# A change to a kernel

A Trainium2 kernel in raw Bass. Each change is traced through the code before it is run; then its result is given, and at the end why.

## The inputs

From the reference program:

~~~python
kernel_name = 'mk_decoder_preln_d2_seqx_r8_765c23'
~~~

The reference program's inputs, by name, type and shape:

~~~text
x: float32 [16, 64, 128]
ctx_1024: float32 [16, 64, 128]
fside_BxSx4_0: float32 [16, 64, 4]
L0_attn_Wr: float32 [1024, 128]
L0_attn_br: float32 [1024]
L0_attn_Wk: float32 [1024, 128]
L0_attn_bk: float32 [1024]
L0_attn_Wv: float32 [1024, 128]
L0_attn_bv: float32 [1024]
L0_attn_Wo: float32 [128, 1024]
L0_attn_bo: float32 [128]
L0_attn_time_decay: float32 [1024]
L0_attn_U: float32 [1024]
L0_xattn_Wq: float32 [1024, 128]
L0_xattn_bq: float32 [1024]
L0_xattn_Wk: float32 [1024, 128]
L0_xattn_bk: float32 [1024]
L0_xattn_Wv: float32 [1024, 128]
L0_xattn_bv: float32 [1024]
L0_xattn_Wo: float32 [128, 1024]
L0_xattn_bo: float32 [128]
L0_xattn_Wg: float32 [16, 8]
L0_xattn_bg: float32 [16]
L0_ffn_w_gate: float32 [384, 128]
L0_ffn_w_up: float32 [384, 128]
L0_ffn_w_down: float32 [128, 384]
L1_attn_W_qkv: float32 [128, 384]
L1_attn_b_qkv: float32 [384]
L1_xattn_Wq: float32 [128, 16, 8]
L1_xattn_Wk: float32 [128, 16, 8]
L1_xattn_Wv: float32 [128, 16, 8]
L1_xattn_Wo: float32 [16, 8, 128]
L1_ffn_rhs: float32 [128, 128]
~~~

## The kernel

This version passes the check below. Parts that the changes do not touch are left out, as marked.

~~~python
import math
from contextlib import ExitStack
import numpy as np
import concourse.bass as bass
from concourse import mybir
F32 = mybir.dt.float32
BF16 = mybir.dt.bfloat16
ALU = mybir.AluOpType
ACT = mybir.ActivationFunctionType
AX = mybir.AxisListType
P = 128
B, S, D = 16, 64, 128
TOK = B * S
HALF = TOK // 2
TILES = TOK // P
H = 16
NCH = 8
HID = 3
BLK = 32
LN_EPS = 1e-5
MAGIC = 12582912.0
QMAX16 = 32767.0
TWO_PI_HI = 6.28125
TWO_PI_LO = 2.0 * math.pi - 6.28125
PI_IN = 3.141592
CONST_COLS = dict(ident=128, mean=128, t_rem=64, scan_mask=512, head_mask=8, half_mask=2, q_delta=16, pick=135, j_mask=8, phase=1, low=1, high=1,
                  turn=1)
PAR_COLS = dict(br=8, bk=8, bv=8, td=8, u=8, bo=1, xbq=8, xbk=8, xbv=8, xbo=1, bg=2, wg=16, abq=1, abk=1, abv=16,
                box_n=128)
def offsets(cols):
    at, found = 0, {}
    for name, n in cols.items():
        found[name] = (at, at + n)
        at += n
    return found, at
CONST_AT, CONST_N = offsets(CONST_COLS)
PAR_AT, PAR_N = offsets(PAR_COLS)
class Semaphores:
    pass
def build_program(nc, xT, ctxT, boxes, rkvo, par_in, const_in, xw_in, ffn_in, l1_in, out, g_scratch):
    with ExitStack() as ctx:
        def sb(name, shape, dt=F32):
            return ctx.enter_context(nc.sbuf_tensor(name, shape, dt))
        def sem(name):
            return ctx.enter_context(nc.semaphore(name))
        pA, pB, pC, pD = (ctx.enter_context(nc.psum_tensor(n, [P, 1024], F32)) for n in ("pA", "pB", "pC", "pD"))
        x = sb("x", [P, TOK])
        xn = sb("xn", [P, TOK])
        xc = sb("xc", [P, TOK])
        sq = sb("sq", [P, TOK])
        logg = sb("logg", [P, TILES, H * S])
        const = sb("const", [P, CONST_N])
        par = sb("par", [P, PAR_N])
        xw = sb("xw", [P, 4 * 1024])
# ... lines 55 to 57 left out
        der = sb("der", [P, 40])
# ... lines 59 to 62 left out
        def c(name):
            a, b = CONST_AT[name]
            return const[:, a:b]
        def p(name, i=None, n=1):
            a, b = PAR_AT[name]
            return par[:, a:b] if i is None else par[:, bass.ds(a + i, n)]
        ident, mean_w = c("ident"), c("mean")
        def carver(arena):
            at = [0]
            def carve(n):
                at[0] += n
                assert at[0] <= arena.shape[1], at[0]
                return arena[:, at[0] - n:at[0]]
            return carve
        cg = carver(arena_a)
        feat = cg(4096)
        turns = cg(4096)
        g_sb = cg(8192)
        raw_m = g_sb[:, 0:2048]
        box_m = cg(1024)
# ... lines 83 to 86 left out
        w_o = [cb(128) for _ in range(2)]
# ... lines 88 to 94 left out
        sum_ev = [cb(HALF) for _ in range(2)]
        y_sb = [cb(HALF) for _ in range(2)]
        ca = carver(arena_a)
        ctx_b = [ca(P) for _ in range(2)]
        q_x = [ca(NCH * P).rearrange("p (c t) -> p c t", c=NCH) for _ in range(2)]
        k_bd = [ca(NCH * 2 * P).rearrange("p (c s t) -> p c s t", c=NCH, s=2) for _ in range(2)]
        v_bd = [[ca(NCH * 130).rearrange("p (c s d) -> p c s d", c=NCH, s=2) for _ in range(2)] for _ in range(2)]
        s_x = [ca(1024) for _ in range(2)]
        pt_x = [ca(1024).rearrange("p (c t) -> p c t", c=NCH) for _ in range(2)]
        on_x = [ca(1024) for _ in range(2)]
        ot_x = [ca(1024).rearrange("p (c t) -> p c t", c=NCH) for _ in range(2)]
# ... lines 106 to 139 left out
        s.par_in = sem("par_in")
# ... lines 141 to 143 left out
        s.xw_in = sem("xw_in")
# ... lines 145 to 148 left out
        s.wo_in0 = sem("wo_in0")
        s.wo_in1 = sem("wo_in1")
        s.g_out = sem("g_out")
        s.g_in = sem("g_in")
        s.ctx_in0 = sem("ctx_in0")
        s.ctx_in1 = sem("ctx_in1")
        s.out_out = sem("out_out")
        s.consts_set = sem("consts_set")
        s.par_set = sem("par_set")
        s.bd_zero = sem("bd_zero")
# ... lines 159 to 173 left out
        s.g_psum = sem("g_psum")
        s.g_relu = sem("g_relu")
        s.g_log = sem("g_log")
# ... lines 177 to 179 left out
        s.ln_var = sem("ln_var")
        s.ln_ln = sem("ln_ln")
        s.ln_rstd = sem("ln_rstd")
# ... lines 183 to 204 left out
        s.y_done = sem("y_done")
        s.o_acc = sem("o_acc")
        s.x1_done = sem("x1_done")
        s.bo2_psum = sem("bo2_psum")
        s.bo2_done = sem("bo2_done")
        s.q_psum = sem("q_psum")
        s.q_done = sem("q_done")
        s.kx_psum = sem("kx_psum")
        s.kx_done = sem("kx_done")
        s.vx_psum = sem("vx_psum")
# ... lines 215 to 228 left out
        s.ones_set = sem("ones_set")
# ... lines 230 to 288 left out
        wo_in = [s.wo_in0, s.wo_in1]
        ctx_in = [s.ctx_in0, s.ctx_in1]
# ... lines 291 to 293 left out
        def var_bank(n, h):
            return half(pC if n == 2 else pB, h)
        def half(t, h):
            return t[:, h * HALF:(h + 1) * HALF]
        def heads(t, n=H):
            return t.rearrange("p (h k) -> p h k", h=n)
        def cols(t, n):
            return t.unsqueeze(2).to_broadcast([t.shape[0], t.shape[1], n])
        def rows(t, n):
            return t.unsqueeze(1).to_broadcast([t.shape[0], n, t.shape[1]])
        def o_place(cc):
            return (pD, 130 * cc) if cc < 3 else (pD, 512 + 130 * (cc - 3)) if cc < 6 else (pB, 512 + 130 * (cc - 6))
        block = ctx.enter_context(nc.Block())
        def run_steps(eng, step):
            step(0, 0, True, True, False, False)
            step(1, 1, True, True, True, False)
            with eng.Fori(2, TILES - 3, 2) as t:
                step(t, 0, True, True, True, True)
                step(t + 1, 1, True, True, True, True)
            step(TILES - 2, 0, True, True, True, True)
            step(TILES - 1, 1, False, True, True, True)
            step(TILES, 0, False, False, True, True)
            step(TILES + 1, 1, False, False, False, True)
        def run_tiles(eng, step):
            step(0, 0, False, True)
            with eng.Fori(1, TILES - 2, 2) as t:
                step(t, 1, True, True)
                step(t + 1, 0, True, True)
            step(TILES - 1, 1, True, False)
        def run_chunks(eng, step):
            for n in range(4):
                step(n, n // 2, n % 2, n // 2 % 2, True, n > 0, n)
            with eng.Fori(2, NCH - 1, 2) as ch:
                for j in range(4):
                    step(2 * ch + j, ch + j // 2, j % 2, j // 2 % 2, True, True, 99)
            step(2 * NCH, NCH, 0, 0, False, True, 99)
        @block.sync
        def _(sp):
            for h in range(2):
                sp.dma_start(half(x, h), half(xT, h)).then_inc(s.x_in[h], 16)
            sp.dma_start(const[:], const_in).then_inc(s.const_in, 16)
            sp.dma_start(par[:], par_in).then_inc(s.par_in, 16)
            for i in range(4):
                sp.dma_start(raw_m[32 * i:32 * i + 32, :], boxes[i % 2].partition_broadcast(32)).then_inc(s.boxes_in, 16)
            for j in range(2):
                sp.dma_start(w_rkv[j], rkvo[j, :, 0:384]).then_inc(w_in[j], 16)
                sp.dma_start(w_o[j], rkvo[j, :, 384:512]).then_inc(wo_in[j], 16)
            sp.dma_start(xw[:], xw_in).then_inc(s.xw_in, 16)
            sp.dma_start(ffn_w[:], ffn_in).then_inc(s.ffn_in, 16)
            sp.dma_start(l1w[:], l1_in).then_inc(s.l1_in, 16)
            def weights_rkv(ch, j):
                sp.wait_ge(s.r_psum, 2 * (ch + j) - 2)
                sp.dma_start(w_rkv[j], rkvo[bass.ds(ch + j, 1), :, 0:384].rearrange("o p n -> p (o n)")).then_inc(w_in[j], 16)
            def weights_o(ch, j):
                sp.wait_ge(s.o_acc, 2 * (ch + j) - 2)
                sp.dma_start(w_o[j], rkvo[bass.ds(ch + j, 1), :, 384:512].rearrange("o p n -> p (o n)")).then_inc(wo_in[j], 16)
            weights_rkv(2, 0)
            weights_rkv(2, 1)
            weights_o(2, 0)
            for hd in range(H):
                if hd % 8 == 0:
                    sp.wait_ge(s.g_log, hd // 4 + 2)
                sp.dma_start(g_scratch.rearrange("(b o q) (h m) -> h q (b o) m", o=4, q=16, m=S)[hd],
                             g_sb[16 * (hd % 8):16 * (hd % 8) + 16, 4096 * (hd // 8):4096 * (hd // 8) + 4096]
                             .rearrange("p (k m) -> p k m", m=S)).then_inc(s.g_out, 16)
            weights_o(2, 1)
            with sp.Fori(4, NCH - 1, 2) as ch:
                for j in range(2):
                    weights_rkv(ch, j)
                    weights_o(ch, j)
            sp.wait_ge(s.g_out, 16 * 16)
            sp.dma_start(logg[:], g_scratch.rearrange("(t p) k -> p t k", p=P)).then_inc(s.g_in, 16)
            sp.wait_ge(s.g_log, 4)
            for j in range(2):
                sp.dma_start(ctx_b[j], ctxT[:, j * P:(j + 1) * P]).then_inc(ctx_in[j], 16)
            with sp.Fori(2, TILES - 1, 2) as t:
                for j in range(2):
                    sp.wait_ge(s.vx_psum, t + j - 1)
                    sp.dma_start(ctx_b[j], ctxT[:, bass.ds((t + j) * P, P)]).then_inc(ctx_in[j], 16)
            sp.wait_ge(s.a_vp, TILES)
            for j in range(2):
                sp.dma_start(xb1[j], ctxT[:, j * P:(j + 1) * P]).then_inc(ctx1_in[j], 16)
            with sp.Fori(2, TILES - 1, 2) as t:
                for j in range(2):
                    sp.wait_ge(s.a_vp, TILES + t + j - 1)
                    sp.dma_start(xb1[j], ctxT[:, bass.ds((t + j) * P, P)]).then_inc(ctx1_in[j], 16)
            for h in range(2):
                sp.wait_ge(s.t_y, h + 1)
# ... lines 382 to 385 left out
        def _(pe):
            def mm(o, l, r, start=True, stop=True, **kw):
                return nc.tensor.matmul(o, l, r, start=start, stop=stop, **kw)
            def ln_mean(n, h):
                mm(half(pA, h), mean_w, half(x, h)).then_inc(s.ln_mean, 1)
            def ln_var(n, h):
                pe.wait_ge(s.ln_sq, 2 * n + h + 1)
                mm(var_bank(n, h), mean_w, half(sq, h)).then_inc(s.ln_var, 1)
            pe.wait_ge(s.const_in, 16)
            for h in range(2):
                pe.wait_ge(s.x_in[h], 16)
                ln_mean(0, h)
            for h in range(2):
                ln_var(0, h)
            def box_product(first, end):
                pe.wait_ge(s.gw_set, 1)
                for n in range(first, end):
                    cc, j = n // 8, n % 8
                    if n in (0, 4):
                        pe.wait_ge(s.box_sin, 1 + n // 4)
                    if n >= 2:
                        pe.wait_ge(s.g_relu, n - 1)
                    mm(half(pD, n % 2), turns[:, cc * P:(cc + 1) * P], feat[:, j * HALF:(j + 1) * HALF])\
                        .then_inc(s.g_psum, 1)
            def rwkv(n, ch, h, u, front, back, n_static):
                if front:
                    if h == 0:
                        pe.wait_ge(w_in[u], 16 * (n_static // 4 + 1) if n_static < 99 else 8 * (ch - u) + 16)
                    if n_static < 2:
                        pe.wait_ge(s.mix_done, 3 * h + 3)
                    else:
                        pe.wait_ge(s.z_done, n - 1)
                        pe.wait_ge(s.eu_done, n - 1)
                    mm(half(pA, h), w_rkv[u][:, 128:256], half(x_mix[1], h)).then_inc(s.k_psum, 1)
                    if n_static >= 2:
                        pe.wait_ge(s.euv_done, n - 1)
                    mm(half(pB, h), w_rkv[u][:, 256:384], half(x_mix[2], h)).then_inc(s.v_psum, 1)
                    if n_static >= 2:
                        pe.wait_ge(s.er_done, n - 1)
                    mm(half(pC, h), w_rkv[u][:, 0:128], half(x_mix[0], h)).then_inc(s.r_psum, 1)
                if n_static == 1:
                    box_product(0, 10)
                if n_static == 2:
                    box_product(10, 16)
                    pe.wait_ge(s.g_relu, 16)
                    for i in range(2):
                        mm(half(pD, i), ident, half(x, i), stop=False, skip_group_check=True)
                if n_static >= 2:
                    if h == 0:
                        pe.wait_ge(wo_in[1 - u], 16 * ((n_static - 2) // 4 + 1) if n_static < 99 else 8 * (ch + u))
                    pe.wait_ge(s.y_done, n - 1)
                    mm(half(pD, h), w_o[1 - u], y_sb[h], start=False, stop=False, skip_group_check=True)\
                        .then_inc(s.o_acc, 1)
            run_chunks(pe, rwkv)
            pe.wait_ge(s.xw_in, 16)
            wq, wk, wv, wo = (xw[:, 1024 * i:1024 * (i + 1)] for i in range(4))
            pe.wait_ge(s.er_done, 2 * NCH)
            for cc in range(NCH):
                last = mm(pC[:, 0:1], wo[:, cc * P:(cc + 1) * P], p("xbv", cc), start=cc == 0, stop=cc == NCH - 1)
            last.then_inc(s.bo2_psum, 1)
            pe.wait_ge(s.x1_done, 1)
            pe.wait_ge(s.z_done, 2 * NCH)
            pe.wait_ge(s.eu_done, 2 * NCH)
            ln_mean(1, 0)
            pe.wait_ge(s.y_done, 2 * NCH)
            mm(half(pD, 1), w_o[1], y_sb[1], start=False, stop=False, skip_group_check=True).then_inc(s.o_acc, 1)
            def x_q(t):
                for cc in range(NCH):
                    last = mm(pA[:, cc * P:(cc + 1) * P], wq[:, cc * P:(cc + 1) * P], xn[:, bass.ds(t * P, P)])
                last.then_inc(s.q_psum, 1)
            def x_k(t, u):
                pe.wait_ge(ctx_in[u], 8 * t + 16 - 8 * u)
                for cc in range(NCH):
                    last = mm(pC[:, cc * P:(cc + 1) * P], wk[:, cc * P:(cc + 1) * P], ctx_b[u])
                last.then_inc(s.kx_psum, 1)
            def x_v(t, u):
                pe.wait_ge(s.kx_done, 2 * t + 2)
                for sl in range(2):
                    last = mm(half(pC, sl), ctx_b[u], wv[:, 512 * sl:512 * sl + 512])
                last.then_inc(s.vx_psum, 1)
            def x_out_transposed(t, u):
                pe.wait_ge(s.on_done, t + 1)
                for cc in range(NCH):
                    last = nc.tensor.transpose(pB[:, cc * P:(cc + 1) * P], on_x[u][:, cc * P:(cc + 1) * P], ident)
                last.then_inc(s.to_psum, 1)
            def x_wo(t, u):
                pe.wait_ge(s.ot_done, t + 1)
                for cc in range(NCH):
                    last = mm(pD[:, 0:P], wo[:, cc * P:(cc + 1) * P], ot_x[u][:, cc, :], start=cc == 0, stop=cc == NCH - 1)
                last.then_inc(s.wo_psum, 1)
            def xattn(t, u, prev, nxt):
                pe.wait_ge(s.q_done, 2 * t + 2)
                pe.wait_ge(s.kx_done, 2 * t + 2)
                for cc in range(NCH):
                    for b in range(2):
# ... lines 481 to 515 left out
                        last = mm(bank[64 * b:64 * b + 64, at:at + 130], pt_x[u][:, cc, 64 * b:64 * b + 64],
                                  v_bd[u][b][:, cc, :, :])
                last.then_inc(s.o_psum, 1)
            pe.wait_ge(s.bo2_done, 1)
            x_k(0, 0)
            pe.wait_ge(s.x1_done, 2)
            ln_mean(1, 1)
            pe.wait_ge(s.euv_done, 2 * NCH)
            ln_var(1, 0)
            x_v(0, 0)
            ln_var(1, 1)
            pe.wait_ge(s.ln_xc, 4)
            pe.wait_ge(s.ln_done, 3)
            x_q(0)
# ... lines 530 to 539 left out
            def spread_max(n):
                pe.wait_ge(s.f_amax, n + 1)
                mm(pD[:, 512:640], mean_w, f_diag).then_inc(s.f_bc, 1)
# ... lines 543 to 680 left out
        def _(act):
            def ln_square(n, h):
                act.wait_ge(s.ln_xc, 2 * n + h + 1)
                nc.scalar.activation(half(sq, h), half(xc, h), ACT.Square).then_inc(s.ln_sq, 1)
            def ln_rstd(n, h):
                act.wait_ge(s.ln_var, 2 * n + h + 1)
                nc.scalar.activation(half(sq, h), var_bank(n, h), ACT.Ln, bias=eps[:]).then_inc(s.ln_ln, 1)
                act.wait_ge(s.ln_ln, 2 * n + h + 1)
                nc.scalar.activation(half(sq, h), half(sq, h), ACT.Exp, scale=-0.5).then_inc(s.ln_rstd, 1)
            def layer_norm(n):
                for h in range(2):
                    ln_square(n, h)
                for h in range(2):
                    ln_rstd(n, h)
            TABLES = "natural_log_exp_and_others"
# ... lines 696 to 704 left out
            def side(t, h):
                return t[:, 2048 * h:2048 * h + 2048]
# ... lines 707 to 717 left out
            for h in range(2):
                act.wait_ge(s.box_b1, h + 1)
                nc.scalar.activation(side(feat[0:64], h), side(feat[0:64], h), ACT.Ln).then_inc(s.box_ln, 1)
                act.wait_ge(s.box_ln, h + 1)
                act.wait_ge(s.box_wh, 1)
                nc.scalar.activation(side(turns, h), side(feat, h), ACT.Identity, scale=100.0 / (2 * math.pi),
                                     bias=c("turn")).then_inc(s.box_t, 1)
                act.wait_ge(s.box_t, h + 1)
                nc.scalar.activation(side(feat, h), side(feat, h), ACT.Copy, scale=100.0).then_inc(s.box_f, 1)
            for h in range(2):
                act.wait_ge(s.box_cl, h + 1)
                nc.scalar.activation(side(feat, h), side(feat, h), ACT.Sin, bias=c("phase")).then_inc(s.box_sin, 1)
            nc.scalar.preload_act_table_set(TABLES)
            act.wait_ge(s.par_set, 5)
            def rwkv(n, ch, h, u, front, back, n_static):
                if front:
                    n1 = n + 1 if isinstance(n, int) else act.to_reg(n + 1)
                    act.wait_ge(s.par_in, 16)
                    act.wait_ge(s.z_done, n1)
                    if n_static >= 2:
                        act.wait_ge(s.sume_done, n - 1)
                    nc.scalar.activation(e_sh[h][:, 1:HALF + 1], z_sb[h], ACT.Exp, bias=p("bk", ch)).then_inc(s.e_done, 1)
                    act.wait_ge(s.par_set, 5)
                    act.wait_ge(s.k_psum, n1)
                    if n_static >= 2:
                        act.wait_ge(s.euv_done, n - 1)
                        act.wait_ge(s.b_done, n - 1)
                    nc.scalar.activation(eu[h], half(pA, h), ACT.Exp, bias=der[:, bass.ds(8 + ch, 1)])\
                        .then_inc(s.eu_done, 1)
                if back:
                    act.wait_ge(s.d_done, n)
                    nc.scalar.activation(er[1 - h], er[1 - h], ACT.Ln).then_inc(s.d_log, 1)
                    act.wait_ge(s.d_log, n)
                    nc.scalar.activation(er[1 - h], er[1 - h], ACT.Exp, scale=-1.0).then_inc(s.d_inv, 1)
                if front:
                    act.wait_ge(s.par_set, 5)
                    act.wait_ge(s.r_psum, n1)
                    if n_static >= 2:
                        act.wait_ge(s.y_done, n - 1)
                    nc.scalar.activation(er[h], half(pC, h), ACT.Exp, bias=der[:, bass.ds(16 + ch, 1)], scale=-1.0)\
                        .then_inc(s.er_done, 1)
                if n_static < 3:
                    for k in ((0, 1, 2, 3), (4, 5, 6, 7, 8, 9), (10, 11, 12, 13, 14, 15))[n_static]:
                        act.wait_ge(s.g_psum, k + 1)
                        nc.scalar.activation(g_sb[:, k * HALF:(k + 1) * HALF], half(pD, k % 2), ACT.Relu,
                                             bias=der[:, 26 + k // 8:27 + k // 8]).then_inc(s.g_relu, 1)
                if n_static in (2, 3):
                    for k in ((0,), (1, 2, 3))[n_static - 2]:
                        quarter = g_sb[:, 2048 * k:2048 * k + 2048]
                        act.wait_ge(s.g_relu, 4 * k + 4)
                        nc.scalar.activation(quarter, quarter, ACT.Ln, bias=der[:, 28:29]).then_inc(s.g_log, 1)
            run_chunks(act, rwkv)
            def x_values(t, u):
                act.wait_ge(s.vx_psum, t + 1)
                for b in range(2):
                    for sl in range(2):
                        nc.scalar.activation(v_bd[u][b][64 * sl:64 * sl + 64, :, sl, 0:64],
                                             pC[64 * b:64 * b + 64, 512 * sl:512 * sl + 512]
                                             .rearrange("p (c d) -> p c d", c=NCH), ACT.Copy).then_inc(s.vx_done, 1)
            def x_out(t, u):
                act.wait_ge(s.to_psum, t + 1)
                nc.scalar.activation(ot_x[u].rearrange("p c t -> p (c t)"), pB[:, :], ACT.Copy).then_inc(s.ot_done, 1)
            def xattn(t, u, prev, nxt):
                if prev:
                    x_out(t - 1, 1 - u)
                act.wait_ge(s.t_psum, t + 1)
                nc.scalar.activation(pt_x[u].rearrange("p c t -> p (c t)"), pB[:, :], ACT.Exp).then_inc(s.pt_done, 1)
                if nxt:
                    if prev:
                        act.wait_ge(s.o_psum, t)
                    x_values(t + 1, 1 - u)
            ln_square(1, 0)
            ln_square(1, 1)
            ln_rstd(1, 0)
            act.wait_ge(s.bd_zero, 8)
            x_values(0, 0)
            ln_rstd(1, 1)
            run_tiles(act, xattn)
            act.wait_ge(s.w_tr, 1)
            nc.scalar.activation(ffn_wT[:, 0:1024], pC[:, :], ACT.Copy)
            nc.scalar.activation(ffn_wT[:, 1024:1152], pA[:, 512:640], ACT.Copy).then_inc(s.w_done, 1)
            ln_square(2, 0)
            ln_rstd(2, 0)
# ... lines 801 to 816 left out
                def values(t, u, static_n):
                    n = base + t
                    act.wait_ge(s.a_ones, 12)
                    act.wait_ge(s.a_vp, n + 1)
                    if static_n is None or static_n >= 2:
                        act.wait_ge(s.a_o, n - 1)
                    for b in range(2):
                        for sl in range(2):
                            nc.scalar.activation(v1[u][b][64 * sl:64 * sl + 64, :, sl, 0:8],
                                                 pC[64 * b:64 * b + 64, 0:P].rearrange("p (c s d) -> p c s d", c=8, s=2)
                                                 [:, :, sl, :], ACT.Copy).then_inc(s.a_v, 1)
# ... lines 828 to 867 left out
        def _(pool):
# ... lines 869 to 879 left out
            n_wh = small_n[64:128, 0:64].rearrange("p (b o) -> p b o", b=B).unsqueeze(3).to_broadcast([64, B, 4, S])
            pool.wait_ge(s.consts_set, 2)
            pool.wait_ge(s.box_wh_ln, 2)
            g.tensor_tensor(f4[64:128], n_wh, m_wh, ALU.subtract).then_inc(s.box_wh, 1)
            def rwkv(n, ch, h, u, front, back, n_static):
                if not front:
                    return
                pool.wait_ge(s.eu_clip, n + 1)
                pool.wait_ge(s.sume_done, n + 1)
                g.tensor_tensor(sum_e[h], sum_e[h], eu[h], ALU.add).then_inc(s.b_done, 1)
                pool.wait_ge(s.euv_done, n + 1)
                pool.wait_ge(s.sumev_done, n + 1)
                g.tensor_tensor(sum_ev[h], sum_ev[h], euv[h], ALU.add).then_inc(s.a_done, 1)
            run_chunks(pool, rwkv)
            pool.wait_ge(s.g_out, 16 * 16)
            for u in range(2):
                g.memset(k_bd[u].rearrange("p c s t -> p (c s t)"), 0.0).then_inc(s.ones_set, 1)
                for b in range(2):
                    g.memset(v_bd[u][b].rearrange("p c s d -> p (c s d)"), 0.0).then_inc(s.ones_set, 1)
            pool.wait_ge(s.ones_set, 6)
            for u in range(2):
                for b in range(2):
                    for sl in range(2):
                        g.memset(v_bd[u][b][64 * sl:64 * sl + 64, :, sl, 64:65], 1.0).then_inc(s.bd_zero, 1)
            pool.wait_ge(s.bd_zero, 8)
            w3 = ffn_w[:].rearrange("p (k i) -> p k i", i=BLK)
            t3 = wq_t.rearrange("p (k i) -> p k i", i=BLK)
            pool.wait_ge(s.w_s, 1)
            g.tensor_tensor(t3, w3, cols(wq_r, BLK), ALU.mult).then_inc(s.w_n, 1)
            pool.wait_ge(s.w_n, 1)
            g.tensor_scalar(wq_t, wq_t, MAGIC, MAGIC, ALU.add, ALU.subtract).then_inc(s.w_r, 1)
            pool.wait_ge(s.w_r, 1)
            g.tensor_scalar(wq_t, wq_t, 7.0, -8.0, ALU.min, ALU.max).then_inc(s.w_c, 1)
            pool.wait_ge(s.w_c, 1)
            g.tensor_tensor(t3, t3, cols(wq_s, BLK), ALU.mult).then_inc(s.w_q, 1)
            pool.wait_ge(s.x3_done, 2)
            for u in range(2):
                for b in range(2):
                    g.memset(v1[u][b].rearrange("p c s d -> p (c s d)"), 0.0).then_inc(s.a_ones, 1)
            pool.wait_ge(s.a_ones, 4)
            for u in range(2):
                for b in range(2):
# ... lines 922 to 924 left out
            def copy_tile(t, u, static):
                if static and t == 1:
                    pool.wait_ge(s.ln_done, 8)
                if not static or t >= 2:
                    pool.wait_ge(s.a_vp, t - 1)
                g.tensor_copy(xb1[u], xn[:, bass.ds(t * P, P)]).then_inc(s.xb_done, 1)
            def step(t, u, nxt, now, prev, prev2):
                if nxt:
                    copy_tile(t + 1, 1 - u, isinstance(t, int))
                if prev:
                    pool.wait_ge(s.a_on, t)
                    if not isinstance(t, int) or t >= 3:
                        pool.wait_ge(s.a_to, t - 2)
                    g.tensor_tensor(om1[1 - u], on1[1 - u].rearrange("p (h d) -> p d h", d=8).unsqueeze(2)
                                    .to_broadcast([P, 8, 8, H]),
                                    c("j_mask").unsqueeze(1).unsqueeze(3).to_broadcast([P, 8, 8, H]), ALU.mult)\
                        .then_inc(s.a_om, 1)
# ... lines 942 to 945 left out
        def _(dve):
            v_ = nc.vector
            linked = [0]
            def link(ins):
                linked[0] += 1
                ins.then_inc(s.dve_step, 1)
                dve.wait_ge(s.dve_step, linked[0])
            def ln_centre(n, h):
                dve.wait_ge(s.ln_mean, 2 * n + h + 1)
                v_.tensor_tensor(half(xc, h), half(x, h), half(pA, h), ALU.subtract).then_inc(s.ln_xc, 1)
            def ln_scale(n, h):
                dve.wait_ge(s.ln_rstd, 2 * n + h + 1)
                o, a, b = half(xn, h), half(xc, h), half(sq, h)
                if n == 0:
                    o, a, b = (xnp[:, 8 * h:8 * h + 8, 1:S + 1], *(t.rearrange("p (b s) -> p b s", s=S) for t in (a, b)))
                v_.tensor_tensor(o, a, b, ALU.mult).then_inc(s.ln_done, 1)
            def layer_norm(n):
                for h in range(2):
                    ln_centre(n, h)
                for h in range(2):
                    ln_scale(n, h)
# ... lines 967 to 1003 left out
            def side(t, h):
                return t[:, 2048 * h:2048 * h + 2048]
            for h in range(2):
                dve.wait_ge(s.box_abs, h + 1)
                v_.tensor_scalar(side(feat[0:64], h), side(feat[0:64], h), 0.001, None, ALU.max).then_inc(s.box_b1, 1)
            v_.tensor_scalar(der[:, 0:8], p("td"), 0.0, -1.0, ALU.max, ALU.mult).then_inc(s.par_set, 1)
            v_.tensor_tensor(der[:, 8:16], p("u"), p("bk"), ALU.add).then_inc(s.par_set, 1)
            v_.tensor_scalar(der[:, 16:24], p("br"), -1.0, None, ALU.mult).then_inc(s.par_set, 1)
            v_.tensor_scalar(der[:, 26:28], p("bg"), -1e-6, None, ALU.add).then_inc(s.par_set, 1)
            dve.wait_ge(s.const_in, 16)
            v_.tensor_copy(ident16[:], ident).then_inc(s.par_set, 1)
            for h in range(2):
# ... lines 1016 to 1025 left out
            t_rem = rows(c("t_rem"), 8)
            def rwkv(n, ch, h, u, front, back, n_static):
                if front:
                    dve.wait_ge(s.k_psum, n + 1)
                    if n_static >= 2:
                        dve.wait_ge(s.e_done, n - 1)
                    v_.scalar_tensor_tensor(z_sb[h].rearrange("p (b s) -> p b s", b=8), t_rem, der[:, bass.ds(ch, 1)],
                                            half(pA, h).rearrange("p (b s) -> p b s", b=8), ALU.mult, ALU.add)\
                        .then_inc(s.z_done, 1)
                if back:
                    dve.wait_ge(s.er_done, n)
                    v_.tensor_scalar(er[1 - h], er[1 - h], 2.0 ** 43, None, ALU.min).then_inc(s.er_clip, 1)
                    dve.wait_ge(s.b_done, n)
                    dve.wait_ge(s.er_clip, n)
                    v_.scalar_tensor_tensor(er[1 - h], er[1 - h], 1.0, sum_e[1 - h], ALU.add, ALU.mult)\
                        .then_inc(s.d_done, 1)
                    if not front:
                        dve.wait_ge(s.o_acc, 2 * NCH - 1)
                        v_.tensor_scalar(half(x, 0), half(pD, 0), p("bo"), None, ALU.add).then_inc(s.x1_done, 1)
                if front:
                    dve.wait_ge(s.e_done, n + 1)
                    e = e_sh[h][:, 1:HALF + 1]
                    v_.tensor_scalar(e, e, math.exp(-20.0), math.exp(10.0), ALU.max, ALU.min).then_inc(s.e_clip, 1)
                    dve.wait_ge(s.v_psum, n + 1)
                    dve.wait_ge(s.e_clip, n + 1)
                    v_.scalar_tensor_tensor(ev_sh[h][:, 1:HALF + 1], half(pB, h), p("bv", ch), e, ALU.add, ALU.mult)\
                        .then_inc(s.ev_done, 1)
                    v_.tensor_tensor_scan(sum_e[h], e_sh[h][:, 0:HALF], c("scan_mask"), 0.0, ALU.add, ALU.mult)\
                        .then_inc(s.sume_done, 1)
                    dve.wait_ge(s.ev_done, n + 1)
                    if n_static >= 2:
                        dve.wait_ge(s.a_done, n - 1)
                    dve.wait_ge(s.eu_done, n + 1)
                    v_.tensor_scalar(eu[h], eu[h], math.exp(-20.0), math.exp(10.0), ALU.max, ALU.min).then_inc(s.eu_clip, 1)
                    dve.wait_ge(s.eu_clip, n + 1)
                    v_.scalar_tensor_tensor(euv[h], half(pB, h), p("bv", ch), eu[h], ALU.add, ALU.mult)\
                        .then_inc(s.euv_done, 1)
                    v_.tensor_tensor_scan(sum_ev[h], ev_sh[h][:, 0:HALF], c("scan_mask"), 0.0, ALU.add, ALU.mult)\
                        .then_inc(s.sumev_done, 1)
                if back:
                    dve.wait_ge(s.d_inv, n)
                    dve.wait_ge(s.a_done, n)
                    if n_static >= 3:
                        dve.wait_ge(s.o_acc, n - 2)
                    v_.tensor_tensor(y_sb[1 - h], sum_ev[1 - h], er[1 - h], ALU.mult).then_inc(s.y_done, 1)
            run_chunks(dve, rwkv)
            dve.wait_ge(s.bo2_psum, 1)
            v_.tensor_scalar(der[:, 24:25], pC[:, 0:1], p("xbo"), None, ALU.add).then_inc(s.bo2_done, 1)
            dve.wait_ge(s.x1_done, 1)
            ln_centre(1, 0)
            dve.wait_ge(s.o_acc, 2 * NCH)
            v_.tensor_scalar(half(x, 1), half(pD, 1), p("bo"), None, ALU.add).then_inc(s.x1_done, 1)
            def x_queries(t, u):
                dve.wait_ge(s.q_psum, t + 1)
                for k in range(2):
                    v_.tensor_tensor(q_x[u][:, 4 * k:4 * k + 4, :], half(pA, k).rearrange("p (c t) -> p c t", c=4),
                                     cols(p("xbq")[:, 4 * k:4 * k + 4], P), ALU.add).then_inc(s.q_done, 1)
            def x_keys(t, u):
                dve.wait_ge(s.kx_psum, t + 1)
                for sl in range(2):
                    r = slice(64 * sl, 64 * sl + 64)
                    v_.tensor_tensor(k_bd[u][r, :, sl, :], pC[r, :].rearrange("p (c t) -> p c t", c=NCH),
                                     cols(p("xbk"), P)[r], ALU.add).then_inc(s.kx_done, 1)
# ... lines 1089 to 1102 left out
            def x_residual(t):
                dve.wait_ge(s.wo_psum, t + 1)
                xs = x[:, bass.ds(t * P, P)]
                v_.scalar_tensor_tensor(xs, pD[:, 0:P], der[:, 24:25], xs, ALU.add, ALU.add).then_inc(s.x2_done, 1)
            def xattn(t, u, prev, nxt):
# ... lines 1108 to 1117 left out
                v_.tensor_tensor(heads(s_x[u]), heads(s_x[u]), cols(mx, S), ALU.subtract).then_inc(s.s_done, 1)
                if nxt:
                    x_keys(t + 1, 1 - u)
                if prev:
                    x_residual(t - 1)
                if nxt:
                    x_queries(t + 1, 1 - u)
            dve.wait_ge(s.bd_zero, 8)
            x_keys(0, 0)
            dve.wait_ge(s.x1_done, 2)
            ln_centre(1, 1)
            ln_scale(1, 0)
            ln_scale(1, 1)
            x_queries(0, 0)
            dve.wait_ge(s.bo2_done, 1)
            dve.wait_ge(s.g_in, 16)
            dve.wait_ge(s.ffn_in, 16)
            link(v_.tensor_reduce(wq_s, ffn_w[:].rearrange("p (k i) -> p k i", i=BLK), axis=AX.X, op=ALU.max,
                                  apply_absolute_value=True))
# ... lines 1137 to 1146 left out
            def amax(src, column=0):
                return v_.tensor_reduce(small[:, column:column + 1], src, axis=AX.X, op=ALU.max, apply_absolute_value=True)
# ... lines 1149 to 1173 left out
            def piece_maxima(src, done):
                for j in range(2 * HID):
                    dve.wait_ge(s.h_done, done + j + 1)
                    last = amax(src[:, j * HALF:(j + 1) * HALF], j)
                link(last)
# ... lines 1179 to 1288 left out
            def tiles4(t, h):
                return half(t, h).rearrange("p (t d) -> p t d", d=D)
# ... lines 1291 to 1317 left out
def constants():
    q = np.arange(P)
    found = dict(
        ident=np.eye(P),
        mean=np.full((P, P), 1.0 / D),
        t_rem=np.tile(S - 1.0 - np.arange(S), (P, 1)),
        scan_mask=np.tile(np.arange(HALF) % S != 0, (P, 1)),
# ... lines 1325 to 1335 left out
def kernel(**inputs):
# ... lines 1337 to 1339 left out
    def chunked(v):
        return v.reshape(-1, P).T
# ... lines 1342 to 1347 left out
    par = dict(
# ... lines 1349 to 1351 left out
        xbo=a["L0_xattn_bo"][:, None],
# ... lines 1353 to 1355 left out
        abv=np.tile(a["L1_attn_b_qkv"][2 * P:].reshape(H, 8).T, (16, 1)),
# ... lines 1357 to 1360 left out
    wv = a["L0_xattn_Wv"].T.reshape(D, 8, 2, 64).transpose(0, 2, 1, 3).reshape(D, 1024)
    wo = a["L0_xattn_Wo"].T.reshape(NCH, P, D).transpose(1, 0, 2).reshape(P, 1024)
    xw = np.concatenate([a["L0_xattn_Wq"].T, a["L0_xattn_Wk"].T, wv, wo], axis=1)
# ... lines 1364 to 1373 left out
    args = [nc.dram_tensor(k, v.shape, F32, kind="ExternalInput").ap() for k, v in arrays.items()]
    out = nc.dram_tensor("out", (TOK, D), F32, kind="ExternalOutput").ap()
    g_scratch = nc.dram_tensor("g_scratch", (TOK, 1024), F32, kind="Internal").ap()
# ... lines 1377 to 1380 left out
~~~

## The check

Each version is built for the chip and then run in the instruction-level simulator with its race detector on. The run must end, and the outputs must be finite and agree with the reference within bounds. A version can fail by a data race, a semaphore race, a deadlock, NaN or inf, wrong values, a read of memory that it has not written, or a refusal by the build. The simulator fills memory that was never written with NaN and refuses most reads of bytes that still belong to an earlier tile. The race detector takes semaphore waits and drains, with what follows from them, as order. Queue order serves between TensorE's matmuls and transposes, except in the row-tile case below; on another engine it does not order a compute instruction's write after an earlier compute instruction's read, whatever the distance. It also counts as data races, when nothing orders them, two engines on one PSUM bank and 32-partition quadrant, reads included; two matmuls from different row tiles of one tiling mode into one bank and quadrant; and two Pool instructions in which different Q7 cores both read or both write the same 16 partitions, the cores being counted from each operand's start partition. A wait on an engine's compute instruction covers its earlier compute instructions. Most reads of SBUF or PSUM bytes last written under another tensor's name are refused, padding included.

## Change 1, to the kernel above

~~~diff
--- before.py
+++ after.py
@@ -45,6 +45,8 @@
             return ctx.enter_context(nc.semaphore(name))
         pA, pB, pC, pD = (ctx.enter_context(nc.psum_tensor(n, [P, 1024], F32)) for n in ("pA", "pB", "pC", "pD"))
         x = sb("x", [P, TOK])
+        ctx_tiles = [sb(f"ctx_tile{j}", [P, P]) for j in range(2)]
+        ctx_b = [t[:] for t in ctx_tiles]
         xn = sb("xn", [P, TOK])
         xc = sb("xc", [P, TOK])
         sq = sb("sq", [P, TOK])
@@ -76,7 +78,7 @@
             return carve
         cg = carver(arena_a)
         feat = cg(4096)
-        turns = cg(4096)
+        turns = cg(4160)
         g_sb = cg(8192)
         raw_m = g_sb[:, 0:2048]
         box_m = cg(1024)
@@ -95,10 +97,9 @@
         sum_ev = [cb(HALF) for _ in range(2)]
         y_sb = [cb(HALF) for _ in range(2)]
         ca = carver(arena_a)
-        ctx_b = [ca(P) for _ in range(2)]
-        q_x = [ca(NCH * P).rearrange("p (c t) -> p c t", c=NCH) for _ in range(2)]
         k_bd = [ca(NCH * 2 * P).rearrange("p (c s t) -> p c s t", c=NCH, s=2) for _ in range(2)]
         v_bd = [[ca(NCH * 130).rearrange("p (c s d) -> p c s d", c=NCH, s=2) for _ in range(2)] for _ in range(2)]
+        q_x = [ca(NCH * P).rearrange("p (c t) -> p c t", c=NCH) for _ in range(2)]
         s_x = [ca(1024) for _ in range(2)]
         pt_x = [ca(1024).rearrange("p (c t) -> p c t", c=NCH) for _ in range(2)]
         on_x = [ca(1024) for _ in range(2)]
@@ -149,6 +150,7 @@
         s.wo_in0 = sem("wo_in0")
         s.wo_in1 = sem("wo_in1")
         s.g_out = sem("g_out")
+        s.g_in0 = sem("g_in0")
         s.g_in = sem("g_in")
         s.ctx_in0 = sem("ctx_in0")
         s.ctx_in1 = sem("ctx_in1")
@@ -339,6 +341,8 @@
                 sp.dma_start(w_rkv[j], rkvo[j, :, 0:384]).then_inc(w_in[j], 16)
                 sp.dma_start(w_o[j], rkvo[j, :, 384:512]).then_inc(wo_in[j], 16)
             sp.dma_start(xw[:], xw_in).then_inc(s.xw_in, 16)
+            for j in range(2):
+                sp.dma_start(ctx_b[j], ctxT[:, j * P:(j + 1) * P]).then_inc(ctx_in[j], 16)
             sp.dma_start(ffn_w[:], ffn_in).then_inc(s.ffn_in, 16)
             sp.dma_start(l1w[:], l1_in).then_inc(s.l1_in, 16)
             def weights_rkv(ch, j):
@@ -347,25 +351,20 @@
             def weights_o(ch, j):
                 sp.wait_ge(s.o_acc, 2 * (ch + j) - 2)
                 sp.dma_start(w_o[j], rkvo[bass.ds(ch + j, 1), :, 384:512].rearrange("o p n -> p (o n)")).then_inc(wo_in[j], 16)
-            weights_rkv(2, 0)
-            weights_rkv(2, 1)
-            weights_o(2, 0)
+            with sp.Fori(2, NCH - 1, 2) as ch:
+                for j in range(2):
+                    weights_rkv(ch, j)
+                    weights_o(ch, j)
             for hd in range(H):
                 if hd % 8 == 0:
-                    sp.wait_ge(s.g_log, hd // 4 + 2)
+                    sp.wait_ge(s.g_log, 5 + hd)
                 sp.dma_start(g_scratch.rearrange("(b o q) (h m) -> h q (b o) m", o=4, q=16, m=S)[hd],
                              g_sb[16 * (hd % 8):16 * (hd % 8) + 16, 4096 * (hd // 8):4096 * (hd // 8) + 4096]
                              .rearrange("p (k m) -> p k m", m=S)).then_inc(s.g_out, 16)
-            weights_o(2, 1)
-            with sp.Fori(4, NCH - 1, 2) as ch:
-                for j in range(2):
-                    weights_rkv(ch, j)
-                    weights_o(ch, j)
             sp.wait_ge(s.g_out, 16 * 16)
-            sp.dma_start(logg[:], g_scratch.rearrange("(t p) k -> p t k", p=P)).then_inc(s.g_in, 16)
-            sp.wait_ge(s.g_log, 4)
-            for j in range(2):
-                sp.dma_start(ctx_b[j], ctxT[:, j * P:(j + 1) * P]).then_inc(ctx_in[j], 16)
+            by_tile = g_scratch.rearrange("(t p) k -> p t k", p=P)
+            sp.dma_start(logg[:, 0:1], by_tile[:, 0:1]).then_inc(s.g_in0, 16)
+            sp.dma_start(logg[:, 1:TILES], by_tile[:, 1:TILES]).then_inc(s.g_in, 16)
             with sp.Fori(2, TILES - 1, 2) as t:
                 for j in range(2):
                     sp.wait_ge(s.vx_psum, t + j - 1)
@@ -397,6 +396,26 @@
                 ln_mean(0, h)
             for h in range(2):
                 ln_var(0, h)
+            pe.wait_ge(s.xw_in, 16)
+            pe.wait_ge(s.par_in, 16)
+            wq, wk, wv, wo = (xw[:, 1024 * i:1024 * (i + 1)] for i in range(4))
+            for cc in range(NCH):
+                last = mm(pC[:, 0:1], wo[:, cc * P:(cc + 1) * P], p("xbv", cc), start=cc == 0, stop=cc == NCH - 1)
+            last.then_inc(s.bo2_psum, 1)
+            def x_q(t):
+                for cc in range(NCH):
+                    last = mm(pA[:, cc * P:(cc + 1) * P], wq[:, cc * P:(cc + 1) * P], xn[:, bass.ds(t * P, P)])
+                last.then_inc(s.q_psum, 1)
+            def x_k(t, u):
+                pe.wait_ge(ctx_in[u], 8 * t + 16 - 8 * u)
+                for cc in range(NCH):
+                    last = mm(pC[:, cc * P:(cc + 1) * P], wk[:, cc * P:(cc + 1) * P], ctx_b[u])
+                last.then_inc(s.kx_psum, 1)
+            def x_v(t, u):
+                pe.wait_ge(s.kx_done, 2 * t + 2)
+                for sl in range(2):
+                    last = mm(half(pC, sl), ctx_b[u], wv[:, 512 * sl:512 * sl + 512])
+                last.then_inc(s.vx_psum, 1)
             def box_product(first, end):
                 pe.wait_ge(s.gw_set, 1)
                 for n in range(first, end):
@@ -422,47 +441,38 @@
                     mm(half(pB, h), w_rkv[u][:, 256:384], half(x_mix[2], h)).then_inc(s.v_psum, 1)
                     if n_static >= 2:
                         pe.wait_ge(s.er_done, n - 1)
+                    if n_static == 0:
+                        pe.wait_ge(s.bo2_done, 1)
                     mm(half(pC, h), w_rkv[u][:, 0:128], half(x_mix[0], h)).then_inc(s.r_psum, 1)
                 if n_static == 1:
-                    box_product(0, 10)
+                    box_product(0, 6)
                 if n_static == 2:
+                    box_product(6, 10)
+                if n_static == 3:
                     box_product(10, 16)
                     pe.wait_ge(s.g_relu, 16)
                     for i in range(2):
                         mm(half(pD, i), ident, half(x, i), stop=False, skip_group_check=True)
-                if n_static >= 2:
+                if n_static == 3:
+                    pe.wait_ge(wo_in[0], 16)
+                    pe.wait_ge(s.y_done, 1)
+                    mm(half(pD, 0), w_o[0], y_sb[0], start=False, stop=False, skip_group_check=True)\
+                        .then_inc(s.o_acc, 1)
+                if n_static >= 3:
                     if h == 0:
                         pe.wait_ge(wo_in[1 - u], 16 * ((n_static - 2) // 4 + 1) if n_static < 99 else 8 * (ch + u))
                     pe.wait_ge(s.y_done, n - 1)
                     mm(half(pD, h), w_o[1 - u], y_sb[h], start=False, stop=False, skip_group_check=True)\
                         .then_inc(s.o_acc, 1)
             run_chunks(pe, rwkv)
-            pe.wait_ge(s.xw_in, 16)
-            wq, wk, wv, wo = (xw[:, 1024 * i:1024 * (i + 1)] for i in range(4))
             pe.wait_ge(s.er_done, 2 * NCH)
-            for cc in range(NCH):
-                last = mm(pC[:, 0:1], wo[:, cc * P:(cc + 1) * P], p("xbv", cc), start=cc == 0, stop=cc == NCH - 1)
-            last.then_inc(s.bo2_psum, 1)
+            x_k(0, 0)
             pe.wait_ge(s.x1_done, 1)
             pe.wait_ge(s.z_done, 2 * NCH)
             pe.wait_ge(s.eu_done, 2 * NCH)
             ln_mean(1, 0)
             pe.wait_ge(s.y_done, 2 * NCH)
             mm(half(pD, 1), w_o[1], y_sb[1], start=False, stop=False, skip_group_check=True).then_inc(s.o_acc, 1)
-            def x_q(t):
-                for cc in range(NCH):
-                    last = mm(pA[:, cc * P:(cc + 1) * P], wq[:, cc * P:(cc + 1) * P], xn[:, bass.ds(t * P, P)])
-                last.then_inc(s.q_psum, 1)
-            def x_k(t, u):
-                pe.wait_ge(ctx_in[u], 8 * t + 16 - 8 * u)
-                for cc in range(NCH):
-                    last = mm(pC[:, cc * P:(cc + 1) * P], wk[:, cc * P:(cc + 1) * P], ctx_b[u])
-                last.then_inc(s.kx_psum, 1)
-            def x_v(t, u):
-                pe.wait_ge(s.kx_done, 2 * t + 2)
-                for sl in range(2):
-                    last = mm(half(pC, sl), ctx_b[u], wv[:, 512 * sl:512 * sl + 512])
-                last.then_inc(s.vx_psum, 1)
             def x_out_transposed(t, u):
                 pe.wait_ge(s.on_done, t + 1)
                 for cc in range(NCH):
@@ -516,14 +526,12 @@
                         last = mm(bank[64 * b:64 * b + 64, at:at + 130], pt_x[u][:, cc, 64 * b:64 * b + 64],
                                   v_bd[u][b][:, cc, :, :])
                 last.then_inc(s.o_psum, 1)
-            pe.wait_ge(s.bo2_done, 1)
-            x_k(0, 0)
             pe.wait_ge(s.x1_done, 2)
             ln_mean(1, 1)
             pe.wait_ge(s.euv_done, 2 * NCH)
             ln_var(1, 0)
+            ln_var(1, 1)
             x_v(0, 0)
-            ln_var(1, 1)
             pe.wait_ge(s.ln_xc, 4)
             pe.wait_ge(s.ln_done, 3)
             x_q(0)
@@ -728,6 +736,9 @@
                 act.wait_ge(s.box_cl, h + 1)
                 nc.scalar.activation(side(feat, h), side(feat, h), ACT.Sin, bias=c("phase")).then_inc(s.box_sin, 1)
             nc.scalar.preload_act_table_set(TABLES)
+            def log_g(columns):
+                act.wait_ge(s.g_relu, 16)
+                nc.scalar.activation(g_sb[:, columns], g_sb[:, columns], ACT.Ln, bias=der[:, 28:29]).then_inc(s.g_log, 1)
             act.wait_ge(s.par_set, 5)
             def rwkv(n, ch, h, u, front, back, n_static):
                 if front:
@@ -756,16 +767,15 @@
                         act.wait_ge(s.y_done, n - 1)
                     nc.scalar.activation(er[h], half(pC, h), ACT.Exp, bias=der[:, bass.ds(16 + ch, 1)], scale=-1.0)\
                         .then_inc(s.er_done, 1)
-                if n_static < 3:
-                    for k in ((0, 1, 2, 3), (4, 5, 6, 7, 8, 9), (10, 11, 12, 13, 14, 15))[n_static]:
+                if n_static < 4:
+                    for k in range(4 * n_static, 4 * n_static + 4):
                         act.wait_ge(s.g_psum, k + 1)
                         nc.scalar.activation(g_sb[:, k * HALF:(k + 1) * HALF], half(pD, k % 2), ACT.Relu,
                                              bias=der[:, 26 + k // 8:27 + k // 8]).then_inc(s.g_relu, 1)
-                if n_static in (2, 3):
-                    for k in ((0,), (1, 2, 3))[n_static - 2]:
-                        quarter = g_sb[:, 2048 * k:2048 * k + 2048]
-                        act.wait_ge(s.g_relu, 4 * k + 4)
-                        nc.scalar.activation(quarter, quarter, ACT.Ln, bias=der[:, 28:29]).then_inc(s.g_log, 1)
+                if n_static == 3:
+                    log_g(slice(0, 2048))
+                if front and n_static > 3:
+                    log_g(bass.ds(n * HALF, HALF))
             run_chunks(act, rwkv)
             def x_values(t, u):
                 act.wait_ge(s.vx_psum, t + 1)
@@ -789,9 +799,11 @@
             ln_square(1, 0)
             ln_square(1, 1)
             ln_rstd(1, 0)
+            ln_rstd(1, 1)
+            act.wait_ge(s.bd_zero, 4)
+            x_values(0, 0)
             act.wait_ge(s.bd_zero, 8)
-            x_values(0, 0)
-            ln_rstd(1, 1)
+            act.wait_ge(s.g_out, 16 * 16)
             run_tiles(act, xattn)
             act.wait_ge(s.w_tr, 1)
             nc.scalar.activation(ffn_wT[:, 0:1024], pC[:, :], ACT.Copy)
@@ -891,17 +903,16 @@
                 pool.wait_ge(s.sumev_done, n + 1)
                 g.tensor_tensor(sum_ev[h], sum_ev[h], euv[h], ALU.add).then_inc(s.a_done, 1)
             run_chunks(pool, rwkv)
-            pool.wait_ge(s.g_out, 16 * 16)
+            pool.wait_ge(s.g_psum, 16)
             for u in range(2):
                 g.memset(k_bd[u].rearrange("p c s t -> p (c s t)"), 0.0).then_inc(s.ones_set, 1)
                 for b in range(2):
                     g.memset(v_bd[u][b].rearrange("p c s d -> p (c s d)"), 0.0).then_inc(s.ones_set, 1)
-            pool.wait_ge(s.ones_set, 6)
-            for u in range(2):
+                pool.wait_ge(s.ones_set, 3 * u + 3)
                 for b in range(2):
                     for sl in range(2):
                         g.memset(v_bd[u][b][64 * sl:64 * sl + 64, :, sl, 64:65], 1.0).then_inc(s.bd_zero, 1)
-            pool.wait_ge(s.bd_zero, 8)
+                pool.wait_ge(s.bd_zero, 4 * u + 4)
             w3 = ffn_w[:].rearrange("p (k i) -> p k i", i=BLK)
             t3 = wq_t.rearrange("p (k i) -> p k i", i=BLK)
             pool.wait_ge(s.w_s, 1)
@@ -1009,6 +1020,8 @@
             v_.tensor_scalar(der[:, 0:8], p("td"), 0.0, -1.0, ALU.max, ALU.mult).then_inc(s.par_set, 1)
             v_.tensor_tensor(der[:, 8:16], p("u"), p("bk"), ALU.add).then_inc(s.par_set, 1)
             v_.tensor_scalar(der[:, 16:24], p("br"), -1.0, None, ALU.mult).then_inc(s.par_set, 1)
+            dve.wait_ge(s.bo2_psum, 1)
+            v_.tensor_scalar(der[:, 24:25], pC[:, 0:1], p("xbo"), None, ALU.add).then_inc(s.bo2_done, 1)
             v_.tensor_scalar(der[:, 26:28], p("bg"), -1e-6, None, ALU.add).then_inc(s.par_set, 1)
             dve.wait_ge(s.const_in, 16)
             v_.tensor_copy(ident16[:], ident).then_inc(s.par_set, 1)
@@ -1069,8 +1082,6 @@
                         dve.wait_ge(s.o_acc, n - 2)
                     v_.tensor_tensor(y_sb[1 - h], sum_ev[1 - h], er[1 - h], ALU.mult).then_inc(s.y_done, 1)
             run_chunks(dve, rwkv)
-            dve.wait_ge(s.bo2_psum, 1)
-            v_.tensor_scalar(der[:, 24:25], pC[:, 0:1], p("xbo"), None, ALU.add).then_inc(s.bo2_done, 1)
             dve.wait_ge(s.x1_done, 1)
             ln_centre(1, 0)
             dve.wait_ge(s.o_acc, 2 * NCH)
@@ -1118,19 +1129,23 @@
                 v_.tensor_tensor(heads(s_x[u]), heads(s_x[u]), cols(mx, S), ALU.subtract).then_inc(s.s_done, 1)
                 if nxt:
                     x_keys(t + 1, 1 - u)
+                if not prev:
+                    dve.wait_ge(s.g_in, 16)
                 if prev:
                     x_residual(t - 1)
                 if nxt:
                     x_queries(t + 1, 1 - u)
-            dve.wait_ge(s.bd_zero, 8)
-            x_keys(0, 0)
             dve.wait_ge(s.x1_done, 2)
             ln_centre(1, 1)
+            dve.wait_ge(s.bd_zero, 4)
+            x_keys(0, 0)
             ln_scale(1, 0)
             ln_scale(1, 1)
+            dve.wait_ge(s.g_out, 16 * 16)
+            dve.wait_ge(s.bd_zero, 8)
             x_queries(0, 0)
             dve.wait_ge(s.bo2_done, 1)
-            dve.wait_ge(s.g_in, 16)
+            dve.wait_ge(s.g_in0, 16)
             dve.wait_ge(s.ffn_in, 16)
             link(v_.tensor_reduce(wq_s, ffn_w[:].rearrange("p (k i) -> p k i", i=BLK), axis=AX.X, op=ALU.max,
                                   apply_absolute_value=True))
~~~

### Trace

1. The hunks in order.
 - `ctx_b` moves from `arena_a` to two own tensors `ctx_tile0/1` of [128,128] fp32.
 - `turns = cg(4160)` shifts `g_sb` by 64 columns.
 - The `ca` order becomes `k_bd`, `v_bd`, `q_x`, `s_x`, and so on.
 - A new semaphore `g_in0`.
 - SP: first `ctx_b` loads move early, the weight loop is unified ahead of the `g_scratch` stores, the `g_log` thresholds become 5 and 13, and the `logg` load splits in two.
 - PE: the `bo2` product moves before the chunks (pC bank 0); box products split 0-5, 6-9, 10-15 over steps 1 to 3; the first `o_acc` product moves to step 3; `x_k(0,0)` moves up; `ln_var(1,1)` precedes `x_v`.
 - ACT: four ReLUs per step for n 0 to 3, then 13 logs; waits on `bd_zero` and `g_out` are rearranged.
 - Pool: waits `g_psum` 16 instead of `g_out`, and interleaves its memsets per u.
 - DVE: `der[:, 24:25]` is computed early, and waits on `bd_zero`, `g_out`, `g_in0`, `g_in` are placed anew.

2. Arena layout. Do early memsets hit live `g_sb`? In the graph carve, `feat` is 0..4096, `turns` 4096..8256, `g_sb` 8256..16448. In the attention carve, `k_bd` is 2 x 2048 = 0..4096 and `v_bd` 4 x 1040 = 4096..8256. Then `q_x` is 8256..10304, `s_x` ..12352, `pt_x` ..14400, `on_x` ..16448, `ot_x` ..18496. So `k_bd` and `v_bd` cover exactly `feat` and `turns`. Their last PE reader is box product 15, which raises `g_psum` to 16, and Pool waits `pool.wait_ge(s.g_psum, 16)`. ACT's Sin writes precede through `box_sin`. Closed by that wait.

3. The tensors over `g_sb`. `q_x` is first written in `x_queries(0, 0)`, after DVE's `dve.wait_ge(s.g_out, 16 * 16)`; `s_x` and any DVE write of `on_x` come later still on DVE. ACT writes `pt_x` after its own `g_out` wait. Sixteen stores of 16 make 256, the full count. The size of `arena_a` is left out; `cg` grows by 64 columns while `ca` shrinks by 256. The tiles add 1 KiB; no total can be formed.

4. `ctx_b` under its new name: SP writes both tiles by DMA before any reader, and `x_k` waits `ctx_in[u]` for 16 at t=0. The loop reload waits `vx_psum` 1 for tile 2, so tile 0's readers are done. Closed.

5. The early `bo2` product. It reads `xw` and `par` after `xw_in` and `par_in`, both from unconditional DMAs. It writes pC bank 0; LayerNorm 0 uses pA and pB, as `var_bank` shows. DVE reads after `bo2_psum`, and PE's first write to pC half 0 follows `pe.wait_ge(s.bo2_done, 1)` at n=0. n=1 uses the other bank. No collision.
 - Could it deadlock? PE passes `ln_var(0, h)` first, which needs DVE's `ln_centre(0, h)`. Its call is left out. ACT shows no layer norm 0 after its box Ln, so its own lies earlier, but DVE's place cannot be read. The remaining chain is DVE `bo2_done`, then PE n=0, with no return edge.
 - `par_set` still counts five, since the moved instruction increments `bo2_done`.

6. Box products against ReLUs: does either engine wait on the other's later step? Product n needs `g_relu` n-1.
 - PE step 1 ends with product 5, needing 4: ACT step 0 gives ReLUs 0-3.
 - PE step 2 ends with product 9, needing 8: ACT step 1 gives 4-7, which need `g_psum` up to 8, and product 7 needs only 6.
 - ACT step 2 does ReLUs 8-11 and needs `g_psum` 12, so PE step 3 must reach product 11. PE step 3's front needs `z_done`, `eu_done`, `euv_done`, `er_done` at 2, all from step 1. Product 10 needs `g_relu` 9, available.
 - Product 14 needs `g_relu` 13, from ACT step 3. That step needs `k_psum` 4 and `r_psum` 4, raised in PE step 3's front before its products, and `y_done` 2 from DVE step 2, which has no `o_acc` wait.
 The interleaving completes.

7. The delayed `o_acc`. DVE step 3 waits `o_acc` 1 only at its final y, after `d_done` 3. ACT's ReLUs 12-15 do not need `y_done` 3. PE then does `g_relu` 16, the identity seeds, the product of `y_sb[0]` with `w_o[0]` (`o_acc` 1), and `y_sb[1]` (`o_acc` 2). At n=3, u=1, so `w_o[1 - u]` is `w_o[0]`, chunk 0: right. Steps 4..15 add 12, step 16 one, the tail one: 16, matching `o_acc` 2*NCH. Seeding with start, then accumulating without it, agrees with the Trainium skill's PSUM page.

8. SP's unified loop. ch=2, j=0: `r_psum` 2, then `o_acc` 2, reached at PE step 3, which needs only the initial weights. j=1: `r_psum` 4 and `o_acc` 4, reached at step 5. Step 4 needs `w_in[0]` 32, already requested; step 6 needs `w_in[1]` 32, issued after `o_acc` 2; step 8 needs `w_in[0]` 48, issued after `o_acc` 4 and `r_psum` 6. The last, ch=6, j=1, needs `o_acc` 12 at step 13, while step 16 needs `wo_in[1]` 64. No cycle, and each wait protects the old weights.

9. Logs. Step 3 logs columns 0..2048 (count 1), and n=4..15 log `bass.ds(n * HALF, HALF)`, ending at 8192. After n=7 the count is 5 and 0..4096 is done, matching `5 + hd` at hd=0; at hd=8 the threshold 13 is the total. ACT's read of its own ReLU output is ordered by `g_relu` 16. While SP reads the first half, ACT writes only the second. Closed.

10. Pool ones. u=0: three zero memsets, `ones_set` 3, four ones, `bd_zero` 4; u=1 gives 6 and 8. A ones memset starting at partition 64 and the next full memset use different cores; `pool.wait_ge(s.bd_zero, 4 * u + 4)` orders them. DVE's `x_keys(0, 0)` and ACT's `x_values(0, 0)` touch only u=0, with `bd_zero` 4. u=1 is used after 8 on both.

11. The tail. `x_k(0, 0)` overwrites pC after `er_done` 16, so ACT's reads are finished. `ln_var(1,1)` needs `ln_sq` 4, from ACT's `ln_square(1, 1)`, which needs DVE's `ln_centre(1, 1)`, now ahead of `x_keys`. `x_v` needs `kx_done` 2, from `x_keys`, whose input was issued earlier. ACT runs both `ln_rstd` before `x_values(0, 0)`, the same order as PE. `x_q(0)` has `ln_xc` 4 and `ln_done` 3. No cycle and no pC overlap.

12. `logg`. Slice 0 has `g_in0` before attention; `if not prev: dve.wait_ge(s.g_in, 16)` falls in t=0, ahead of later tiles. The attention lines that read `logg` are partly left out; the visible t=0 position covers tiles 1..7 if t=0 reads its own tile. Both loads follow `g_out` 256.

13. Weighing: no fault is found in the printed lines. Residual risk lies in the unseen arena size, the unseen position of DVE's LayerNorm 0, and unseen uses of the whole `turns` view. The riskiest new access is Pool's zeroing of `k_bd`/`v_bd` while `g_sb` is still being logged and stored; the 8256-column alignment and the `g_psum` 16 wait close it. The forecast is a pass.

Verdict before the run: it passes the check (chance of passing: 82 in 100).

### Result

The version passed the check.

## Why change 1 passed

A near version failed with a data race:

~~~text
RaceCondition: Serialization hazard (Pool instruction with Q7 core 0 writing SBUF partitions 64-79 then Pool instruction with Q7 core 4 writing SBUF partitions 64-79): the earlier instruction is Pool instruction #53 and engine Pool is only synchronized with Pool instructions through #49 when the current instruction issues; two Q7 cores both reading, or both writing, the same 16 SBUF partitions at the same time can corrupt data and hang the Pool engine (seen on trn2 hardware). Make the Pool engine wait for the earlier instruction's completion before it issues the current one.
Earlier instruction:
[cut]
~~~

From that version to this one:

~~~diff
--- before.py
+++ after.py
@@ -913,5 +913,5 @@
                     for sl in range(2):
                         g.memset(v_bd[u][b][64 * sl:64 * sl + 64, :, sl, 64:65], 1.0).then_inc(s.bd_zero, 1)
-            pool.wait_ge(s.bd_zero, 8)
+                pool.wait_ge(s.bd_zero, 4 * u + 4)
             w3 = ffn_w[:].rearrange("p (k i) -> p k i", i=BLK)
             t3 = wq_t.rearrange("p (k i) -> p k i", i=BLK)
~~~

The easiest place to break is Pool's rewritten memset loop. It now writes the `v_bd[0]` ones before it zeroes `k_bd[1]`, so a 64-partition memset comes directly before a 128-partition one.

By the settled rule, the cores are counted from the operand's start partition. In `v_bd[u][b][64 * sl:64 * sl + 64, :, sl, 64:65]` with sl=1, core 0 serves partitions 64-79. In the following `k_bd[1]` memset, which starts at partition 0, core 4 serves them. The bytes differ, but the message states that two cores writing the same 16 partitions is a hazard.

`pool.wait_ge(s.bd_zero, 4 * u + 4)` inside the loop makes Pool wait for all four u=0 ones before u=1 begins.

The near version had only `pool.wait_ge(s.bd_zero, 8)` after the loop. Its message puts core 0 in #53 and core 4 in a later instruction, with Pool synchronized only through #49. That likely makes #49 the third u=0 zero memset, covered by the `ones_set` wait of 3, #53 the last u=0 ones memset, and the later one the `k_bd[1]` memset.

The kernel before the change finished all the zeros first, waited `ones_set` 6, then wrote all the ones and waited `bd_zero` 8.

On a chip. No chip run of this version is shown, and a pass in the simulator leaves that open.

The trace in hindsight. The forecast was right. Step 10 decided it: it named the start-64 memset, the next full memset, their different cores and the in-loop wait. The near version's message confirms that pairing as a reported hazard.

Recounted: `v_bd` ends at column 8256, `o_acc` reaches 16, the logs number 13, and the thresholds 5 and 13 match.

Steps 3, 5, 12 and 13 rested partly on left-out lines: the size of `arena_a`, DVE's first layer norm, the `logg` readers and any full-width use of `turns`. The pass settles these for the build and simulator check only.

To carry over. When Pool memsets are reordered so that an operand starting at partition 64 comes next to one starting at 0, map the Q7 cores from each start. Check that a completion wait stands between any two that put different cores on the same 16 partitions, even where the bytes are disjoint.
